# A change to a kernel

A Trainium2 kernel in Tile for eight cores. Each change is traced through the code before it is run; then its result is given, and at the end why.

## The inputs

From the reference program:

~~~python
kernel_name = 'mk_xattn_seq_d2_seqx_r2_0ebb34'
~~~

The reference program's inputs, by name, type and shape, before any split over the cores:

~~~text
x: bfloat16 [4, 2048, 512]
ctx_1024: bfloat16 [4, 77, 512]
L0_xattn_Wq: bfloat16 [512, 512]
L0_xattn_Wk: bfloat16 [512, 512]
L0_xattn_Wv: bfloat16 [512, 512]
L0_xattn_gamma_x: bfloat16 [512]
L0_xattn_beta_x: bfloat16 [512]
L0_xattn_gamma_f: bfloat16 [512]
L0_xattn_beta_f: bfloat16 [512]
L1_xattn_W_qkv: bfloat16 [1536, 512]
L1_xattn_b_qkv: bfloat16 [1536]
L1_xattn_W_o: bfloat16 [512, 512]
L1_xattn_b_o: bfloat16 [512]
L1_xattn_ln_gamma: bfloat16 [512]
L1_xattn_ln_beta: bfloat16 [512]
~~~

## The kernel

This version passes the check below.

~~~python
import numpy as np
import ml_dtypes
import concourse.bass as bass
import concourse.tile as tile
from concourse import mybir
from concourse.libnrt import (
    PhysicalAddress,
    get_dma_mask_from_physical,
    logical_to_physical_core_id,
)
BF = mybir.dt.bfloat16
F32 = mybir.dt.float32
AF = mybir.ActivationFunctionType
ALU = mybir.AluOpType
POOL = mybir.EngineType.Pool
SP = mybir.EngineType.SP
D = 512
NK = 77
SCALE = 1.0 / float(np.sqrt(32.0))
EPS = 1e-5
def input_shard_spec():
    return {}
def kernel(tc, ins, outs):
    nc = tc.nc
    out = outs[0][:, :, :].flatten_outer_dims()
    x = ins["x"][:, :, :].flatten_outer_dims()
    ctx = ins["ctx_1024"][:, :, :].flatten_outer_dims()
    out_v = out[:, :].rearrange("(r p c) d -> c p r d", r=8, p=128)
    ident_np = np.eye(128, dtype=np.float32).astype(ml_dtypes.bfloat16)
    ident_d = nc.inline_tensor(ident_np, name="ident_c")
    from contextlib import ExitStack
    with ExitStack() as es:
        const = es.enter_context(tc.tile_pool(name="const", bufs=1))
        wk = es.enter_context(tc.tile_pool(name="work", bufs=2))
        sm = es.enter_context(tc.tile_pool(name="small", bufs=4))
        ps_m = es.enter_context(tc.tile_pool(name="ps_m", bufs=2, space=bass.MemoryType.PSUM))
        ps_s = es.enter_context(tc.tile_pool(name="ps_s", bufs=4, space=bass.MemoryType.PSUM))
        ps_o = es.enter_context(tc.tile_pool(name="ps_o", bufs=2, space=bass.MemoryType.PSUM))
        pid = nc.sync.partition_id()
        def ctile(shape, name, dt=BF):
            return const.tile(shape, dt, name=name)
        ident = ctile([128, 128], "ident")
        ctx_sb = ctile([NK, D], "ctx_sb")
        prm = ctile([28, 128], "prm")
        x_sb = ctile([128, 8, D], "x_sb")
        w0 = {n: ctile([128, 4, D], n) for n in ("Wk", "Wq", "Wv")}
        wqkvT = ctile([128, 4, 3 * D], "wqkvT")
        woT = ctile([128, 4, D], "woT")
        bo = ctile([1, D], "bo")
        ones = ctile([1, 128], "ones")
        g_b = ctile([128, D], "g_b")
        b_b = ctile([128, D], "b_b")
        xr = x[bass.ds(pid * 1024, 1024), :].rearrange("(p c) d -> p c d", p=128)
        def wload(eng, n):
            eng.dma_start(out=w0[n][:], in_=ins["L0_xattn_" + n][:, :].rearrange("(j p) d -> p j d", p=128))
        def xload(c0, c1):
            nc.sync.dma_start(out=x_sb[:, c0:c1, :], in_=xr[:, c0:c1, :])
        nc.scalar.dma_start(out=ident[:], in_=ident_d[:, :])
        vecs = [("L0_xattn_gamma_f", 8), ("L0_xattn_beta_f", 12), ("L0_xattn_gamma_x", 0), ("L0_xattn_beta_x", 4)]
        for n, k in vecs:
            nc.scalar.dma_start(out=prm[k:k + 4, :], in_=ins[n][:].rearrange("(j p) -> j p", p=128))
        nc.scalar.dma_start(out=prm[16:28, :], in_=ins["L1_xattn_b_qkv"][:].rearrange("(j p) -> j p", p=128))
        nc.scalar.preload_act_table_set("natural_log_exp_and_others")
        nc.sync.dma_start(out=ctx_sb[:], in_=ctx[bass.ds((pid // 2) * NK, NK), :])
        xload(0, 2)
        wload(nc.sync, "Wk")
        wload(nc.sync, "Wq")
        xload(2, 4)
        wload(nc.sync, "Wv")
        nc.sync.dma_start_transpose(out=wqkvT[:], in_=ins["L1_xattn_W_qkv"][:, :])
        xload(4, 8)
        nc.sync.dma_start_transpose(out=woT[:], in_=ins["L1_xattn_W_o"][:, :])
        nc.sync.dma_start(out=bo[:], in_=ins["L1_xattn_b_o"][:].unsqueeze(0))
        for t, n in ((g_b, "L1_xattn_ln_gamma"), (b_b, "L1_xattn_ln_beta")):
            nc.sync.dma_start(out=t[:], in_=ins[n][:].partition_broadcast(128))
        eps_t = ctile([128, 1], "eps_t", F32)
        nc.vector.memset(eps_t[:], EPS)
        nc.vector.memset(ones[:], 1.0)
        recv = [ctile([128, 7, D], f"recv{c}") for c in range(8)]
        cK = [ctile([128, 4, 96], f"cK{l}") for l in range(2)]
        cA = [ctile([128, 4, 2, 64], f"cA{l}") for l in range(2)]
        cB = [ctile([128, 4, 4, 32], f"cB{l}") for l in range(2)]
        kT = [ctile([128, 4, 96], f"kT{l}") for l in range(2)]
        vp = [ctile([128, 4, 2, 2, 33], f"vp{l}") for l in range(2)]
        vr = [ctile([128, 4, 4, 33], f"vr{l}") for l in range(2)]
        for l in range(2):
            nc.gpsimd.memset(cK[l][:, :, NK:96], 0.0)
            nc.gpsimd.memset(kT[l][:, :, NK:96], 0.0)
            nc.gpsimd.memset(vp[l][:], 0.0)
            nc.gpsimd.memset(vr[l][:], 0.0)
            for gi in range(2):
                nc.gpsimd.memset(vp[l][64 * gi:64 * gi + 64, :, :, gi, 32], 1.0)
            for g in range(4):
                nc.gpsimd.memset(vr[l][32 * g:32 * g + 13, :, g, 32], 1.0)
        def rstd_of(mv, n, nm):
            p = mv.shape[0]
            l = sm.tile([p, n], F32, name="lnv_" + nm)
            r = sm.tile([p, n], F32, name="rstd_" + nm)
            nc.scalar.activation(out=l[:], in_=mv[:, 0:n, 1], func=AF.Ln, bias=eps_t[:p, :], scale=1.0)
            nc.scalar.activation(out=r[:], in_=l[:], func=AF.Exp, scale=-0.5)
            return r
        def ln_stats(src, mv, k):
            st = sm.tile([src.shape[0], 6], F32, name="st")
            nc.vector.bn_stats(out=st[:], in_=src)
            nc.vector.bn_aggr(out=mv[:, k, :], in_=st[:])
        def affine(eng, dst, src, g, b):
            if eng == "act":
                kw = {}
                if g is not None:
                    kw["scale"] = g
                if b is not None:
                    kw["bias"] = b
                nc.scalar.activation(out=dst, in_=src, func=AF.Identity if kw else AF.Copy, **kw)
            elif g is not None:
                nc.vector.tensor_scalar(out=dst, in0=src, scalar1=g, scalar2=b, op0=ALU.mult, op1=ALU.add)
            elif b is not None:
                nc.vector.tensor_scalar(out=dst, in0=src, scalar1=b, scalar2=None, op0=ALU.add)
            else:
                nc.vector.tensor_copy(out=dst, in_=src)
        pp = ps_m.tile([128, 28], BF, name="pp", tag="mm")
        nc.tensor.transpose(pp[:], prm[:], ident[0:28, 0:28])
        prmT = ctile([128, 28], "prmT", F32)
        nc.vector.tensor_copy(out=prmT[:], in_=pp[:])
        def col(k, j):
            return None if k is None else prmT[:, 4 * k + j:4 * k + j + 1]
        GX, BX, GF, BFc, BQ, BK, BV = range(7)
        def wsl(l, kind, j, c0, c1):
            if l == 0:
                return w0["W" + kind][:, j, c0:c1]
            o = {"q": 0, "k": D, "v": 2 * D}[kind]
            return wqkvT[:, j, o + c0:o + c1]
        def k_prep(l, eng):
            if l == 0:
                mvc = sm.tile([NK, 1, 2], F32, name="mvc")
                ln_stats(ctx_sb[:], mvc, 0)
                rc = rstd_of(mvc, 1, "c")
                src = ctile([NK, D], "fn")
                nc.vector.tensor_scalar(out=src[:], in0=ctx_sb[:], scalar1=mvc[:, 0, 0:1], scalar2=rc[:, 0:1],
                                        op0=ALU.subtract, op1=ALU.mult)
            else:
                src = ctx_sb
            pt = ps_m.tile([128, 4, NK + 1], BF, name="pt", tag="mm")
            for j in range(4):
                nc.tensor.transpose(pt[:, j, 0:NK], src[:, j * 128:(j + 1) * 128], ident[0:NK, 0:NK])
            if l == 0:
                for j in range(4):
                    affine(eng, cK[l][:, j, 0:NK], pt[:, j, 0:NK], col(GF, j), col(BFc, j))
            else:
                affine(eng, cK[l][:, :, 0:NK], pt[:, :, 0:NK], None, None)
            for gi in range(2):
                nc.gpsimd.tensor_copy(out=cA[l][:, :, gi, :], in_=cK[l][:, :, 0:64])
            for g in range(4):
                nc.gpsimd.tensor_copy(out=cB[l][:, :, g, :], in_=cK[l][:, :, 64:96])
            pk = ps_m.tile([128, 4, NK], F32, name="pk", tag="mm")
            for g in range(4):
                for j in range(4):
                    nc.tensor.matmul(pk[:, g, :], wsl(l, "k", j, g * 128, g * 128 + 128), cK[l][:, j, 0:NK],
                                     start=(j == 0), stop=(j == 3))
            if l == 0:
                affine(eng, kT[l][:, :, 0:NK], pk[:], None, None)
            else:
                for g in range(4):
                    affine(eng, kT[l][:, g, 0:NK], pk[:, g, :], None, col(BK, g))
        def v_prep(l, eng):
            pv = ps_m.tile([128, 512], F32, name="pv", tag="mm")
            for j in range(4):
                nc.tensor.matmul(pv[:], cA[l][:, j, :, :].rearrange("p a b -> p (a b)"), wsl(l, "v", j, 0, D),
                                 start=(j == 0), stop=(j == 3))
            for gi in range(2):
                rows = slice(64 * gi, 64 * gi + 64)
                affine(eng, vp[l][rows, :, :, gi, 0:32].rearrange("q r p e -> q p r e"),
                       pv[rows, :].rearrange("q (p gi r e) -> q p gi r e", p=2, gi=2, r=4)[:, :, gi, :, :], None, None)
            pw = ps_m.tile([128, 512], F32, name="pw", tag="mm")
            for j in range(4):
                nc.tensor.matmul(pw[:], cB[l][:, j, :, :].rearrange("p a b -> p (a b)"), wsl(l, "v", j, 0, D),
                                 start=(j == 0), stop=(j == 3))
            for g in range(4):
                rows = slice(32 * g, 32 * g + 32)
                affine(eng, vr[l][rows, :, g, 0:32], pw[rows, 128 * g:128 * g + 128].rearrange("q (r e) -> q r e", r=4),
                       None, None)
        NT, NC_ = 2, 4
        N = NT * 128
        PE, ACT_, DVE_ = mybir.EngineType.PE, mybir.EngineType.Activation, mybir.EngineType.DVE
        X, T, Q, PX, Y, X1, MV, FN, CT, PO = ({} for _ in range(10))
        rden = ctile([128, 2, 8, 4, 4], "rden", F32)
        def norm0(c, pool_norm):
            mv = sm.tile([128, NT, 2], F32, name="mv0")
            for t in range(NT):
                ln_stats(x_sb[:, NT * c + t, :], mv, t)
            r = rstd_of(mv, NT, "x")
            X[c] = []
            for t in range(NT):
                n = wk.tile([128, 512], BF, name=f"xn{t}", bufs=3)
                e = nc.gpsimd if pool_norm else nc.vector
                e.tensor_scalar(out=n[:], in0=x_sb[:, NT * c + t, :], scalar1=mv[:, t, 0:1],
                                scalar2=r[:, t:t + 1], op0=ALU.subtract, op1=ALU.mult)
                X[c].append(n)
        def transposed(k, srcs, g, b, engs):
            pt = ps_m.tile([128, 4, N], BF, name="ptr", tag="mm")
            for j in range(4):
                for t in range(NT):
                    nc.tensor.transpose(pt[:, j, t * 128:t * 128 + 128], srcs[t][:, j * 128:(j + 1) * 128], ident[:])
            dst = wk.tile([128, 4, N], BF, name=f"T_{k[0]}", bufs=3)
            if g is None and b is None:
                w = 4 // len(engs)
                for i, e in enumerate(engs):
                    affine(e, dst[:, i * w:i * w + w, :], pt[:, i * w:i * w + w, :], None, None)
            else:
                for j in range(4):
                    affine(engs[j], dst[:, j, :], pt[:, j, :], col(g, j), col(b, j))
            T[k] = dst
        def project(l, c, half, b, engs):
            if half == 0:
                Q[l, c] = wk.tile([128, 4, N], BF, name=f"qT{l}")
            qT, srcT = Q[l, c], T[l, c]
            g0 = 2 * half
            pq = ps_m.tile([128, 2, N], F32, name="pq", tag="mm")
            for g in range(2):
                for j in range(4):
                    o = (g0 + g) * 128
                    nc.tensor.matmul(pq[:, g, :], wsl(l, "q", j, o, o + 128), srcT[:, j, :],
                                     start=(j == 0), stop=(j == 3))
            if b is None:
                affine(engs[half], qT[:, g0:g0 + 2, :], pq[:], None, None)
            else:
                for g in range(2):
                    affine(engs[half], qT[:, g0 + g, :], pq[:, g, :], None, col(b, g0 + g))
        def scores(l, c, t):
            qT = Q[l, c]
            cs = slice(t * 128, t * 128 + 128)
            ss = [ps_s.tile([128, 3, 128], F32, name="s") for _ in range(4)]
            for p in range(2):
                for gi in range(2):
                    for r in range(4):
                        rows = slice(32 * r, 32 * r + 32)
                        nc.tensor.matmul(ss[r][64 * gi:64 * gi + 64, p, :], kT[l][rows, 2 * p + gi, 0:64],
                                         qT[rows, 2 * p + gi, cs], start=True, stop=True,
                                         tile_position=(32 * r, 64 * gi), skip_group_check=True)
            for g in range(4):
                for r in range(4):
                    rows = slice(32 * r, 32 * r + 32)
                    nc.tensor.matmul(ss[r][32 * g:32 * g + 32, 2, :], kT[l][rows, g, 64:96], qT[rows, g, cs],
                                     start=True, stop=True, tile_position=(32 * r, 32 * g), skip_group_check=True)
            P = []
            for r in range(4):
                pt = wk.tile([128, 3, 128], BF, name=f"P{r}", bufs=3)
                nc.scalar.activation(out=pt[:], in_=ss[r][:], func=AF.Exp, scale=SCALE)
                P.append(pt)
            PX[l, c, t] = P
        def values(l, c, t):
            P = PX[l, c, t]
            y = wk.tile([128, 512], BF, name=f"y{l}{t}", bufs=2)
            yv = y[:].rearrange("q (g r e) -> q r g e", g=4, r=4)
            for h in range(2):
                o = ps_o.tile([128, 2, 4, 33], F32, name="o")
                for i in range(2):
                    r = 2 * h + i
                    of = o[:, i, :, :].rearrange("q g e -> q (g e)")
                    nc.tensor.matmul(of, P[r][:, 2, :], vr[l][:, r, :, :].rearrange("q g e -> q (g e)"),
                                     start=True, stop=False, skip_group_check=True)
                    for p in range(2):
                        nc.tensor.matmul(of[:, 66 * p:66 * p + 66], P[r][:, p, :],
                                         vp[l][:, r, p, :, :].rearrange("q g e -> q (g e)"),
                                         start=False, stop=True, skip_group_check=True)
                rd = rden[:, l, NT * c + t, 2 * h:2 * h + 2, :]
                nc.vector.reciprocal(out=rd, in_=o[:, :, :, 32])
                nc.vector.tensor_tensor(out=yv[:, 2 * h:2 * h + 2, :, :], in0=o[:, :, :, 0:32],
                                        in1=rd.unsqueeze(3).broadcast_to([128, 2, 4, 32]), op=ALU.mult)
            Y[l, c, t] = y
        def add_x(c, t, e):
            z = wk.tile([128, 512], BF, name=f"x1_{t}", bufs=3)
            e.tensor_tensor(out=z[:], in0=Y[0, c, t][:], in1=x_sb[:, NT * c + t, :], op=ALU.add)
            X1[c, t] = z
        def outp(c, t):
            po = ps_m.tile([128, 512], F32, name="po", tag="mm")
            cs = slice(t * 128, (t + 1) * 128)
            nc.tensor.matmul(po[:], ones[:], bo[:], start=True, stop=False, skip_group_check=True)
            for j in range(4):
                nc.tensor.matmul(po[:], T[2, c][:, j, cs], woT[:, j, :], start=False, stop=False, skip_group_check=True)
            for j in range(4):
                nc.tensor.matmul(po[:, j * 128:j * 128 + 128], T[1, c][:, j, cs], ident[:], start=False, stop=(j == 3),
                                 skip_group_check=True)
            mv = sm.tile([128, 1, 2], F32, name="mv1")
            ln_stats(po[:], mv, 0)
            PO[c, t] = (po, mv)
        def outn(c, t):
            po, mv = PO[c, t]
            r = rstd_of(mv, 1, "f")
            n = wk.tile([128, 512], BF, name="xfn", bufs=3)
            nc.vector.tensor_scalar(out=n[:], in0=po[:], scalar1=mv[:, 0, 0:1], scalar2=r[:, 0:1],
                                    op0=ALU.subtract, op1=ALU.mult)
            FN[c, t] = n
        def outg(cc, c, t, e):
            n = FN[c, t]
            g = wk.tile([128, 512], BF, name="xfg")
            e.tensor_tensor(out=g[:], in0=n[:], in1=g_b[:], op=ALU.mult)
            f = ctile([128, 512], f"fin{NT * c + t}")
            e.tensor_tensor(out=f[:], in0=g[:], in1=b_b[:], op=ALU.add)
            deliver(cc, NT * c + t, f)
        def deliver(cc, c, f):
            nc.sync.dma_start(out=out_v[c, :, 0, :], in_=f[:])
            for arm in tc.SwitchCoreId([POOL, SP], n=256):
                rank = arm.logical % 8
                base = arm.logical - rank
                node = arm.node_id_4 & 1
                phys = [logical_to_physical_core_id(base + r, node, trn_type="TRN2") for r in range(8)]
                dst = PhysicalAddress.from_phys(phys[0])
                masks = [get_dma_mask_from_physical(phys[r], phys[0]) for r in range(8)]
                if rank == 0:
                    cc.wait_entry_barrier(synchronizes=[recv[c][:]])
                    cc.wait_inc(cc.sems[c], sum(bin(k).count("1") for k in masks[1:]), acquire=[recv[c][:]])
                    nc.sync.dma_start(out=out_v[c, :, 1:8, :], in_=recv[c][:])
                else:
                    cc.remote_dma(recv[c][:, rank - 1, :], f[:], remote_sem=cc.sems[c], pid=dst.pnc,
                                  routing_id=dst.rid, dma_engine_mask=masks[rank])
        A4, V4 = ["act"] * 4, ["dve"] * 4
        with tc.collective(replica_groups=[list(range(8))], shared_outs=[r[:] for r in recv], sems=8) as cc, \
                tc.manual_schedule(engines={PE}):
            def T0(c):
                transposed((0, c), X[c], GX, BX, V4)
            def P0(c, h):
                project(0, c, h, None, A4)
            def T1(c):
                transposed((1, c), [X1[c, t] for t in range(NT)], None, None, ["act"])
            def P1(c, h):
                project(1, c, h, BQ, A4)
            def V0(c, t):
                values(0, c, t)
                add_x(c, t, nc.vector)
            def V1(c, t):
                values(1, c, t)
            def T2(c):
                transposed((2, c), [Y[1, c, t] for t in range(NT)], None, BV, A4)
            def at(fn, c, *a):
                if 0 <= c < NC_:
                    fn(c, *a)
            norm0(0, False)
            T0(0)
            k_prep(0, "dve")
            P0(0, 0)
            P0(0, 1)
            for s in range(NC_ + 3):
                at(lambda c: scores(0, c, 0), s)
                if s == 0:
                    v_prep(0, "dve")
                if s == 1:
                    v_prep(1, "dve")
                at(lambda c: values(1, c, 1), s - 2)
                if s + 1 < NC_:
                    norm0(s + 1, False)
                    T0(s + 1)
                at(lambda c: scores(0, c, 1), s)
                at(T2, s - 2)
                at(lambda c: V0(c, 0), s)
                at(P0, s + 1 if s + 1 < NC_ else -1, 0)
                at(lambda c: scores(1, c, 0), s - 1)
                at(lambda c: V0(c, 1), s)
                at(lambda c: outp(c, 0), s - 2)
                at(P0, s + 1 if s + 1 < NC_ else -1, 1)
                at(T1, s)
                at(lambda c: outp(c, 1), s - 2)
                at(lambda c: scores(1, c, 1), s - 1)
                at(lambda c: outn(c, 0), s - 2)
                if s == 0:
                    k_prep(1, "dve")
                at(lambda c: V1(c, 0), s - 1)
                at(P1, s, 0)
                at(lambda c: outn(c, 1), s - 2)
                at(P1, s, 1)
                at(lambda c: outg(cc, c, 0, nc.vector if c == 3 else nc.gpsimd), s - 2)
                at(lambda c: outg(cc, c, 1, nc.vector if c == 3 else nc.gpsimd), s - 2)
~~~

## The check

Each version is built for the chip and then run in the instruction-level simulator with its race detector on. The run must end, and the outputs must be finite and agree with the reference within bounds. A version can fail by a data race, a semaphore race, a deadlock, NaN or inf, wrong values, a read of memory that it has not written, or a refusal by the build. The simulator fills memory that was never written with NaN and refuses most reads of bytes that still belong to an earlier tile. Tile gives a tile its slot at its first write; tiles of one tag take their slots in the order in which the code first writes them, while other ready work may be reordered; a deadlock over slots is found when the kernel is built. The race detector takes semaphore waits and drains, with what follows from them, as order. Queue order serves between TensorE's matmuls and transposes, except in the row-tile case below; on another engine it does not order a compute instruction's write after an earlier compute instruction's read, whatever the distance. It also counts as data races, when nothing orders them, two engines on one PSUM bank and 32-partition quadrant, reads included; two matmuls from different row tiles of one tiling mode into one bank and quadrant; and two Pool instructions in which different Q7 cores both read or both write the same 16 partitions, the cores being counted from each operand's start partition. A wait on an engine's compute instruction covers its earlier compute instructions. Most reads of SBUF or PSUM bytes last written under another tensor's name are refused, padding included.

## Change 1, to the kernel above

~~~diff
--- before.py
+++ after.py
@@ -41,13 +41,15 @@
             return const.tile(shape, dt, name=name)
         ident = ctile([128, 128], "ident")
         ctx_sb = ctile([NK, D], "ctx_sb")
-        prm = ctile([28, 128], "prm")
+        prm = ctile([16, 128], "prm")
+        prb = ctile([12, 128], "prb")
         x_sb = ctile([128, 8, D], "x_sb")
         w0 = {n: ctile([128, 4, D], n) for n in ("Wk", "Wq", "Wv")}
         wqkvT = ctile([128, 4, 3 * D], "wqkvT")
         woT = ctile([128, 4, D], "woT")
-        bo = ctile([1, D], "bo")
-        ones = ctile([1, 128], "ones")
+        bo_b = ctile([128, D], "bo_b")
+        bo2 = ctile([128, D], "bo2", F32)
+        warm = ctile([128, D], "warm")
         g_b = ctile([128, D], "g_b")
         b_b = ctile([128, D], "b_b")
         xr = x[bass.ds(pid * 1024, 1024), :].rearrange("(p c) d -> p c d", p=128)
@@ -59,7 +61,6 @@
         vecs = [("L0_xattn_gamma_f", 8), ("L0_xattn_beta_f", 12), ("L0_xattn_gamma_x", 0), ("L0_xattn_beta_x", 4)]
         for n, k in vecs:
             nc.scalar.dma_start(out=prm[k:k + 4, :], in_=ins[n][:].rearrange("(j p) -> j p", p=128))
-        nc.scalar.dma_start(out=prm[16:28, :], in_=ins["L1_xattn_b_qkv"][:].rearrange("(j p) -> j p", p=128))
         nc.scalar.preload_act_table_set("natural_log_exp_and_others")
         nc.sync.dma_start(out=ctx_sb[:], in_=ctx[bass.ds((pid // 2) * NK, NK), :])
         xload(0, 2)
@@ -70,12 +71,13 @@
         nc.sync.dma_start_transpose(out=wqkvT[:], in_=ins["L1_xattn_W_qkv"][:, :])
         xload(4, 8)
         nc.sync.dma_start_transpose(out=woT[:], in_=ins["L1_xattn_W_o"][:, :])
-        nc.sync.dma_start(out=bo[:], in_=ins["L1_xattn_b_o"][:].unsqueeze(0))
+        nc.sync.dma_start(out=prb[:], in_=ins["L1_xattn_b_qkv"][:].rearrange("(j p) -> j p", p=128))
+        nc.sync.dma_start(out=bo_b[:], in_=ins["L1_xattn_b_o"][:].partition_broadcast(128))
         for t, n in ((g_b, "L1_xattn_ln_gamma"), (b_b, "L1_xattn_ln_beta")):
             nc.sync.dma_start(out=t[:], in_=ins[n][:].partition_broadcast(128))
         eps_t = ctile([128, 1], "eps_t", F32)
         nc.vector.memset(eps_t[:], EPS)
-        nc.vector.memset(ones[:], 1.0)
+        nc.vector.memset(warm[:], 0.0)
         recv = [ctile([128, 7, D], f"recv{c}") for c in range(8)]
         cK = [ctile([128, 4, 96], f"cK{l}") for l in range(2)]
         cA = [ctile([128, 4, 2, 64], f"cA{l}") for l in range(2)]
@@ -117,10 +119,15 @@
                 nc.vector.tensor_scalar(out=dst, in0=src, scalar1=b, scalar2=None, op0=ALU.add)
             else:
                 nc.vector.tensor_copy(out=dst, in_=src)
-        pp = ps_m.tile([128, 28], BF, name="pp", tag="mm")
-        nc.tensor.transpose(pp[:], prm[:], ident[0:28, 0:28])
         prmT = ctile([128, 28], "prmT", F32)
-        nc.vector.tensor_copy(out=prmT[:], in_=pp[:])
+        def columns(src, n, k):
+            pp = ps_m.tile([128, 16], BF, name="pp", tag="mm")
+            nc.tensor.transpose(pp[:, 0:n], src[:], ident[0:n, 0:n])
+            nc.vector.tensor_copy(out=prmT[:, k:k + n], in_=pp[:, 0:n])
+        def warmup(n):
+            for _ in range(n):
+                w = ps_m.tile([128, 512], F32, name="warm_ps", tag="mm")
+                nc.tensor.matmul(w[:], warm[:, 0:128], warm[:], start=True, stop=True)
         def col(k, j):
             return None if k is None else prmT[:, 4 * k + j:4 * k + j + 1]
         GX, BX, GF, BFc, BQ, BK, BV = range(7)
@@ -129,28 +136,29 @@
                 return w0["W" + kind][:, j, c0:c1]
             o = {"q": 0, "k": D, "v": 2 * D}[kind]
             return wqkvT[:, j, o + c0:o + c1]
-        def k_prep(l, eng):
-            if l == 0:
-                mvc = sm.tile([NK, 1, 2], F32, name="mvc")
-                ln_stats(ctx_sb[:], mvc, 0)
-                rc = rstd_of(mvc, 1, "c")
-                src = ctile([NK, D], "fn")
-                nc.vector.tensor_scalar(out=src[:], in0=ctx_sb[:], scalar1=mvc[:, 0, 0:1], scalar2=rc[:, 0:1],
-                                        op0=ALU.subtract, op1=ALU.mult)
-            else:
-                src = ctx_sb
+        fn = ctile([NK, D], "fn")
+        def c_norm():
+            mvc = sm.tile([NK, 1, 2], F32, name="mvc")
+            ln_stats(ctx_sb[:], mvc, 0)
+            rc = rstd_of(mvc, 1, "c")
+            nc.vector.tensor_scalar(out=fn[:], in0=ctx_sb[:], scalar1=mvc[:, 0, 0:1], scalar2=rc[:, 0:1],
+                                    op0=ALU.subtract, op1=ALU.mult)
+        def c_prep(l):
+            src = ctx_sb if l else fn
             pt = ps_m.tile([128, 4, NK + 1], BF, name="pt", tag="mm")
             for j in range(4):
                 nc.tensor.transpose(pt[:, j, 0:NK], src[:, j * 128:(j + 1) * 128], ident[0:NK, 0:NK])
             if l == 0:
                 for j in range(4):
-                    affine(eng, cK[l][:, j, 0:NK], pt[:, j, 0:NK], col(GF, j), col(BFc, j))
+                    affine("dve" if j % 2 else "act", cK[l][:, j, 0:NK], pt[:, j, 0:NK], col(GF, j), col(BFc, j))
             else:
-                affine(eng, cK[l][:, :, 0:NK], pt[:, :, 0:NK], None, None)
+                affine("dve", cK[l][:, :, 0:NK], pt[:, :, 0:NK], None, None)
+        def c_copies(l):
             for gi in range(2):
                 nc.gpsimd.tensor_copy(out=cA[l][:, :, gi, :], in_=cK[l][:, :, 0:64])
             for g in range(4):
                 nc.gpsimd.tensor_copy(out=cB[l][:, :, g, :], in_=cK[l][:, :, 64:96])
+        def k_prep(l, eng):
             pk = ps_m.tile([128, 4, NK], F32, name="pk", tag="mm")
             for g in range(4):
                 for j in range(4):
@@ -181,7 +189,7 @@
         NT, NC_ = 2, 4
         N = NT * 128
         PE, ACT_, DVE_ = mybir.EngineType.PE, mybir.EngineType.Activation, mybir.EngineType.DVE
-        X, T, Q, PX, Y, X1, MV, FN, CT, PO = ({} for _ in range(10))
+        X, T, Q, PX, Y, X1, XB, FN, CT, PO = ({} for _ in range(10))
         rden = ctile([128, 2, 8, 4, 4], "rden", F32)
         def norm0(c, pool_norm):
             mv = sm.tile([128, NT, 2], F32, name="mv0")
@@ -271,23 +279,35 @@
             z = wk.tile([128, 512], BF, name=f"x1_{t}", bufs=3)
             e.tensor_tensor(out=z[:], in0=Y[0, c, t][:], in1=x_sb[:, NT * c + t, :], op=ALU.add)
             X1[c, t] = z
+            zb = wk.tile([128, 512], BF, name=f"x1b_{t}", bufs=3)
+            nc.gpsimd.tensor_tensor(out=zb[:], in0=z[:], in1=bo2[:], op=ALU.add)
+            XB[c, t] = zb
+        def bias_o():
+            bvb = ctile([128, 4, 128], "bvb")
+            for j in range(4):
+                nc.vector.tensor_copy(out=bvb[:, j, :], in_=col(BV, j).broadcast_to([128, 128]))
+            pb = ps_m.tile([128, 512], F32, name="pb", tag="mm")
+            for j in range(4):
+                nc.tensor.matmul(pb[:], bvb[:, j, :], woT[:, j, :], start=(j == 0), stop=(j == 3))
+            nc.vector.tensor_tensor(out=bo2[:], in0=pb[:], in1=bo_b[:], op=ALU.add)
+        def T2(c, t):
+            pt = ps_m.tile([128, 4, 128], BF, name="pt2", tag="mm")
+            for j in range(4):
+                nc.tensor.transpose(pt[:, j, :], Y[1, c, t][:, j * 128:(j + 1) * 128], ident[:])
+            dst = wk.tile([128, 4, 128], BF, name="T2", bufs=3)
+            affine("act", dst[:], pt[:], None, None)
+            CT[c, t] = dst
         def outp(c, t):
             po = ps_m.tile([128, 512], F32, name="po", tag="mm")
-            cs = slice(t * 128, (t + 1) * 128)
-            nc.tensor.matmul(po[:], ones[:], bo[:], start=True, stop=False, skip_group_check=True)
-            for j in range(4):
-                nc.tensor.matmul(po[:], T[2, c][:, j, cs], woT[:, j, :], start=False, stop=False, skip_group_check=True)
-            for j in range(4):
-                nc.tensor.matmul(po[:, j * 128:j * 128 + 128], T[1, c][:, j, cs], ident[:], start=False, stop=(j == 3),
-                                 skip_group_check=True)
+            for j in range(4):
+                nc.tensor.matmul(po[:], CT[c, t][:, j, :], woT[:, j, :], start=(j == 0), stop=(j == 3))
+            xf = wk.tile([128, 512], BF, name="xf", bufs=3)
+            nc.vector.tensor_tensor(out=xf[:], in0=po[:], in1=XB[c, t][:], op=ALU.add)
             mv = sm.tile([128, 1, 2], F32, name="mv1")
-            ln_stats(po[:], mv, 0)
-            PO[c, t] = (po, mv)
-        def outn(c, t):
-            po, mv = PO[c, t]
+            ln_stats(xf[:], mv, 0)
             r = rstd_of(mv, 1, "f")
             n = wk.tile([128, 512], BF, name="xfn", bufs=3)
-            nc.vector.tensor_scalar(out=n[:], in0=po[:], scalar1=mv[:, 0, 0:1], scalar2=r[:, 0:1],
+            nc.vector.tensor_scalar(out=n[:], in0=xf[:], scalar1=mv[:, 0, 0:1], scalar2=r[:, 0:1],
                                     op0=ALU.subtract, op1=ALU.mult)
             FN[c, t] = n
         def outg(cc, c, t, e):
@@ -317,7 +337,7 @@
         with tc.collective(replica_groups=[list(range(8))], shared_outs=[r[:] for r in recv], sems=8) as cc, \
                 tc.manual_schedule(engines={PE}):
             def T0(c):
-                transposed((0, c), X[c], GX, BX, V4)
+                transposed((0, c), X[c], GX, BX, ["act", "dve", "act", "dve"] if c == 0 else V4)
             def P0(c, h):
                 project(0, c, h, None, A4)
             def T1(c):
@@ -329,43 +349,55 @@
                 add_x(c, t, nc.vector)
             def V1(c, t):
                 values(1, c, t)
-            def T2(c):
-                transposed((2, c), [Y[1, c, t] for t in range(NT)], None, BV, A4)
-            def at(fn, c, *a):
-                if 0 <= c < NC_:
-                    fn(c, *a)
+            def S0(c, t):
+                scores(0, c, t)
+            def S1(c, t):
+                scores(1, c, t)
+            def O(c, t):
+                outp(c, t)
+                outg(cc, c, t, nc.vector if c == 3 else nc.gpsimd)
+            warmup(12)
+            c_norm()
             norm0(0, False)
+            columns(prm, 16, 0)
+            c_prep(0)
             T0(0)
             k_prep(0, "dve")
-            P0(0, 0)
-            P0(0, 1)
-            for s in range(NC_ + 3):
-                at(lambda c: scores(0, c, 0), s)
-                if s == 0:
-                    v_prep(0, "dve")
-                if s == 1:
-                    v_prep(1, "dve")
-                at(lambda c: values(1, c, 1), s - 2)
-                if s + 1 < NC_:
-                    norm0(s + 1, False)
-                    T0(s + 1)
-                at(lambda c: scores(0, c, 1), s)
-                at(T2, s - 2)
-                at(lambda c: V0(c, 0), s)
-                at(P0, s + 1 if s + 1 < NC_ else -1, 0)
-                at(lambda c: scores(1, c, 0), s - 1)
-                at(lambda c: V0(c, 1), s)
-                at(lambda c: outp(c, 0), s - 2)
-                at(P0, s + 1 if s + 1 < NC_ else -1, 1)
-                at(T1, s)
-                at(lambda c: outp(c, 1), s - 2)
-                at(lambda c: scores(1, c, 1), s - 1)
-                at(lambda c: outn(c, 0), s - 2)
-                if s == 0:
-                    k_prep(1, "dve")
-                at(lambda c: V1(c, 0), s - 1)
-                at(P1, s, 0)
-                at(lambda c: outn(c, 1), s - 2)
-                at(P1, s, 1)
-                at(lambda c: outg(cc, c, 0, nc.vector if c == 3 else nc.gpsimd), s - 2)
-                at(lambda c: outg(cc, c, 1, nc.vector if c == 3 else nc.gpsimd), s - 2)
+            c_copies(0)
+            P0(0, 0); P0(0, 1)
+            norm0(1, True)
+            S0(0, 0)
+            c_prep(1); v_prep(0, "dve")
+            S0(0, 1)
+            c_copies(1)
+            T0(1); V0(0, 0); P0(1, 0); V0(0, 1); P0(1, 1)
+            norm0(2, True)
+            S0(1, 0)
+            columns(prb, 12, 16)
+            T1(0); k_prep(1, "dve")
+            S0(1, 1)
+            P1(0, 0); P1(0, 1); V0(1, 0); v_prep(1, "dve")
+            S1(0, 0)
+            T0(2); bias_o(); V0(1, 1); P0(2, 0)
+            S1(0, 1)
+            P0(2, 1); T1(1); V1(0, 0); norm0(3, True)
+            S0(2, 0)
+            P1(1, 0); V1(0, 1); T2(0, 0); P1(1, 1)
+            S0(2, 1)
+            V0(2, 0); O(0, 0); T2(0, 1)
+            S1(1, 0)
+            T0(3); V0(2, 1); O(0, 1); P0(3, 0)
+            S1(1, 1)
+            P0(3, 1); T1(2); V1(1, 0)
+            S0(3, 0)
+            P1(2, 0); V1(1, 1); T2(1, 0); P1(2, 1)
+            S0(3, 1)
+            V0(3, 0); O(1, 0); T2(1, 1)
+            S1(2, 0)
+            V0(3, 1); O(1, 1)
+            S1(2, 1)
+            T1(3); V1(2, 0); P1(3, 0); P1(3, 1)
+            S1(3, 0)
+            V1(2, 1); T2(2, 0)
+            S1(3, 1)
+            V1(3, 0); O(2, 0); T2(2, 1); T2(3, 0); V1(3, 1); O(3, 0); O(2, 1); T2(3, 1); O(3, 1)
~~~

### Trace

1. The hunks, in order.
 - `prm` shrinks to [16,128] and `prb` [12,128] is new. `bo`/`ones` give way to `bo_b` (bf16), `bo2` (F32) and `warm`.
 - The `L1_xattn_b_qkv` load moves from the scalar queue into `prb` on sync. `bo_b` is loaded by partition broadcast.
 - `memset(warm)` replaces `memset(ones)`.
 - `columns` (PSUM tag "mm") and `warmup` ("mm") are new.
 - `k_prep` is split into `c_norm`, `c_prep`, `c_copies` and `k_prep`.
 - `MV` is renamed `XB`.
 - `add_x` also writes `x1b_{t}` on Pool from `z` and `bo2`. `bias_o` writes `bvb`, `pb` ("mm") and `bo2`. `T2` works per t. `outp` absorbs `outn` through a new tile `xf`.
 - `T0(0)` alternates engines, and the loop over `s` becomes a straight listing.

2. `prm`/`prb`. The four `vecs` loads write rows 0-3, 4-7, 8-11 and 12-15, so all 16 rows exist. `columns(prm, 16, 0)` fills prmT columns 0-15, which are GX, BX, GF and BFc. `columns(prb, 12, 16)` fills 16-27: BQ at 16, BK at 20, BV at 24. `prb[:]` starts at partition 0 and `ident[0:12, 0:12]` matches it. A count of 16 or 12 bf16 columns is even, so the transpose pairs whole words. Is any column read early? `c_prep(0)` and `T0(0)` follow the first call. `k_prep(1)`, `P1(0, ·)` and `bias_o` follow the second. The columns are sound.

3. `warmup(12)`. `warm` is memset over all 128 partitions and 512 columns before the matmuls. Each `warm_ps` tile is one bank of "mm" (2 slots) and nobody reads it. TensorE writes land in issue order, so slot reuse is ordered. The contents are zeros and go nowhere.

4. The `k_prep` split. `fn` is written by `c_norm` before `c_prep(0)`. `cK[0]` is written by `c_prep(0)`, with j even on ACT and j odd on DVE. Both engines read `pt`, a single bank; the Tile page says pairs of different engines on one bank within a tensor are serialized. `k_prep(0)` reads `cK[0]` afterwards. `c_copies(0)` comes before `v_prep(0)`. `c_prep(1)` and `c_copies(1)` come before `v_prep(1)`, and `c_prep(1)` before `k_prep(1)`. Each read has its writer earlier.

5. `bias_o` in itself. `bvb[k, j, m]` holds BV at k for every m, so `pb` sums to BV·Wo on each output row. Adding `bo_b` gives the whole output bias. The copy source `col(BV, j).broadcast_to([128, 128])` is an SBUF read with step 0. The DVE add has one PSUM input, `pb`, and one SBUF input, `bo_b`, which is allowed. The group is one bank with `start` at j = 0. `woT` was loaded whole. The arithmetic matches the old `T2` bias plus the `ones`/`bo` matmul.

6. `bo2` has one writer: `nc.vector.tensor_tensor(out=bo2[:], in0=pb[:], in1=bo_b[:], op=ALU.add)` inside `bias_o`. Its reader is in `add_x`: `nc.gpsimd.tensor_tensor(out=zb[:], in0=z[:], in1=bo2[:], op=ALU.add)`. Does the writer come before every reader? `add_x` is called by every `V0(c, t)`. The listing runs:
 - `T0(1); V0(0, 0); P0(1, 0); V0(0, 1); P0(1, 1)`: reads of `bo2` for (0,0) and (0,1);
 - `P1(0, 0); P1(0, 1); V0(1, 0); v_prep(1, "dve")`: the read for (1,0);
 - `T0(2); bias_o(); V0(1, 1); P0(2, 0)`: only here is it written, followed by the read for (1,1).
 Three reads are traced ahead of the only write.

7. Could the scheduler still put the write first? Dependencies come from the access history in the order in which the code writes instructions. For (0,0) the history of `bo2` holds no write, so there is no read-after-write edge. The later write in `bias_o` instead becomes a write after these reads and must wait for them. Reordering of ready work therefore cannot move the write forward. Nothing else touches `bo2`: no memset, and its declaration `bo2 = ctile([128, D], "bo2", F32)` writes nothing. A tile also gets its slot at its first write, so these reads concern a tile with no contents and no slot. The printed lines do not show whether that is refused while building or met as NaN-filled bytes in simulation. Either way the defect is a read of memory never written.

8. What would follow if the read ran: `zb` for (0,0) would hold NaN, go into `XB[0, 0]`, then `xf`, `fn` statistics and `out`. The read itself comes before any such output.

9. Remaining tags. `P{r}` has 3 slots. At most two earlier P tiles are outstanding at each new `scores`: for example, at `S0(1, 0)` both `V0(0, ·)` are written, and at `S1(1, 0)` only `S0(2, 1)` is pending. `x1b_t` has 3 slots; its fourth tile, in `V0(3, t)`, comes after `O(0, t)`. `T2` has 3 slots; near the end (2,1) and (3,0) are pending together, and `T2(3, 1)` comes after `O(3, 0)` and `O(2, 1)`. `qT0` for chunk 2 comes after `S0(0, 1)`. `Y[1, c, 1]` is written by `V1(c, 1)` before each `T2(c, 1)`. No cycle over slots appears.

10. PSUM stays at 2 + 4 + 2 = 8 banks. SBUF growth is a few KiB of constants plus 12 KiB of work tiles (`x1b_0`, `x1b_1`, `T2`, `xf`), less the old `T_2` at 6 KiB. The total is about 186 KiB of roughly 208, so space closes. `outp` now reads `po` once on DVE with `XB` from SBUF, which is legal. The `pool_norm` operands are all in SBUF, which GpSimd may read.

11. Weighing. Everything except `bo2` closes. The early read of `bo2` in `V0(0, 0)`, `V0(0, 1)` and `V0(1, 0)` holds on every schedule, since the only write is ordered after it. The forecast is a failure by a read of memory that was never written; a NaN report is the less likely form.

Verdict before the run: it reads memory that it has not written, or goes out of bounds (chance of passing: 3 in 100).

### Result

The version read memory that it had not written, or went out of bounds.

~~~text
concourse.bass_interp.WorkerFailure: Worker process crashed during simulation: 1 (exit code 1), 2 (exit code 1), 3 (exit code 1), 4 (exit code 1), 5 (exit code 1), 6 (exit code 1), 7 (exit code 1), 8 (exit code 1)
Worker 1 raised RuntimeError: Attempt to read data for sbuf tensor bo2_125 (id: 17) accessed memory that's uninitialized
(The other workers' errors are in this exception's `raised`, and on stderr.)
~~~

## Trying a fix

Step 6 found this fault. The message's sbuf tensor `bo2_125` (id 17) is the tile `bo2`, and its uninitialized access is the Pool add in `add_x`. A repair must put every such add after `bias_o()`; moving it into `outp` keeps the late weight wait.

~~~diff
--- before.py
+++ after.py
@@ -280,7 +280,4 @@
             e.tensor_tensor(out=z[:], in0=Y[0, c, t][:], in1=x_sb[:, NT * c + t, :], op=ALU.add)
             X1[c, t] = z
-            zb = wk.tile([128, 512], BF, name=f"x1b_{t}", bufs=3)
-            nc.gpsimd.tensor_tensor(out=zb[:], in0=z[:], in1=bo2[:], op=ALU.add)
-            XB[c, t] = zb
         def bias_o():
             bvb = ctile([128, 4, 128], "bvb")
@@ -299,4 +296,7 @@
             CT[c, t] = dst
         def outp(c, t):
+            zb = wk.tile([128, 512], BF, name=f"x1b_{t}", bufs=3)
+            nc.gpsimd.tensor_tensor(out=zb[:], in0=X1[c, t][:], in1=bo2[:], op=ALU.add)
+            XB[c, t] = zb
             po = ps_m.tile([128, 512], F32, name="po", tag="mm")
             for j in range(4):
~~~

The first `O(0, 0)` comes after `bias_o()`, so every read of `bo2` now follows its write. The `x1_{t}` tiles live longer, but the fourth write of each tag, in `V0(3, t)`, still comes after `O(0, t)`, so three slots suffice. No space is added. What remains is a fault that the early crash hid, such as bf16 rounding in `xf` or a refusal over slots; neither looks likely. Chance of passing: 87 in 100.

The patched version passed the check.

The pass confirms that no read of `bo2` comes before its write and that three `x1_{t}` slots suffice; the patched version was not run on a chip. The patch cures the fault. It gives up the early Pool adds: each now stands just before the `xf` add that needs it. Moving `columns(prb, 12, 16)` and `bias_o()` ahead of `V0(0, 0)` would also serve, but TensorE would then wait for `woT` there.

## Why change 1 failed

The check refuses most reads of memory that was never written, and dependencies follow the written order of the code. Before the change, `L1_xattn_b_o` entered `po` by the `ones`/`bo` matmul, whose two tiles were written before the loop over `s` began, and the value bias entered through the old `T2`. After it, `bo2` carries both, and `V0(0, 0)`, `V0(0, 1)` and `V0(1, 0)` read it before `bias_o()` writes it.

A chip would be harmed: the three early tiles would add whatever bytes lay there instead of the output bias, and reach `out` through `xf`.

The trace in hindsight. Step 6 decided it, and step 7 rightly ruled out reordering as a rescue. One number is off: step 10, "about 186 KiB"; the printed tiles sum to roughly 122 KiB of constants plus 66 KiB of work tiles, about 188 before the small pool, so space still closes. The result settles step 7's open doubt: the build went through and the simulator refused the read, so step 8's NaN path was not reached. Step 8 also misnames a tile: `fn` is the normalised context, and the statistics in `outp` are those of `xf`, in `mv`. Steps 3 to 5 and 9 are consistent with the patched version, except that `x1b_{t}` is now written in `outp`, so its fourth tile comes in `O(3, t)`.

To carry over. When a change folds a precomputed constant into an early helper of a hand-ordered schedule, list every call of that helper against the one call that writes the constant.
